# A change to a kernel

A Trainium2 kernel in raw Bass. Each change is traced through the code before it is run; then its result is given, and at the end why.

## The inputs

From the reference program:

~~~python
kernel_name = 'mk_seq_preln_d4_jaxref_r8_244b53'
~~~

The reference program's inputs, by name, type and shape:

~~~text
L0_attn_x: float32 [1, 2048, 128]
L0_attn_W_Q: float32 [16, 64, 128]
L0_attn_b_Q: float32 [16, 64]
L0_attn_W_K: float32 [16, 64, 128]
L0_attn_b_K: float32 [16, 64]
L0_attn_W_V: float32 [16, 64, 128]
L0_attn_b_V: float32 [16, 64]
L0_attn_W_O: float32 [16, 128, 64]
L0_attn_b_O: float32 [128]
L0_ffn_wg: float32 [128, 8]
L0_ffn_W: float32 [8, 128, 128]
L0_ffn_b: float32 [8, 128]
L1_attn_w_q: float32 [128, 1024]
L1_attn_w_k: float32 [128, 1024]
L1_attn_w_v: float32 [128, 1024]
L1_attn_w_u: float32 [1024, 128]
L1_attn_b_u: float32 [128]
L1_ffn_W_r: float32 [128, 128]
L1_ffn_W_k: float32 [128, 128]
L1_ffn_W_v: float32 [128, 128]
L1_ffn_mu_r: float32 [128]
L1_ffn_mu_k: float32 [128]
L2_attn_q_weight: float32 [128, 16, 8]
L2_attn_v_weight: float32 [128, 16, 8]
L2_attn_out_w: float32 [128, 128]
L2_attn_out_b: float32 [128]
L2_ffn_W1: float32 [512, 128]
L2_ffn_b1: float32 [512]
L2_ffn_W2: float32 [128, 512]
L2_ffn_b2: float32 [128]
L3_attn_ext_w1: float32 [5, 128, 64]
L3_attn_ext_b1: float32 [5, 64]
L3_attn_ext_w2: float32 [5, 64]
L3_attn_ext_b2: float32 [5]
L3_attn_qkv_w: float32 [128, 3072]
L3_attn_out_w: float32 [1024, 128]
L3_attn_out_b: float32 [128]
L3_attn_faw: float32 [16, 5]
L3_ffn_w1: float32 [512, 128]
L3_ffn_b1: float32 [512]
L3_ffn_w2: float32 [128, 512]
L3_ffn_b2: float32 [128]
~~~

## The kernel

This version passes the check below. Parts that the changes do not touch are left out, as marked.

~~~python
from contextlib import ExitStack
import numpy as np
import concourse.bass as bass
from concourse import mybir
F32 = mybir.dt.float32
F32R = mybir.dt.float32r
BF16 = mybir.dt.bfloat16
ALU = mybir.AluOpType
ACT = mybir.ActivationFunctionType
AX = mybir.AxisListType
P = 128
T = 2048
D = 128
# ... lines 14 to 16 left out
TPC = CH // P
# ... lines 18 to 22 left out
FF = 512
NJ = FF // P
# ... lines 25 to 33 left out
SCA, SCB, MAXB, OUT, MISC = 0, 2, 4, 6, 7
SLOT_BANK = (MISC, SCB, SCB + 1)
RING = 8
def at_least(engine, sem, value):
    if not (isinstance(value, int) and value <= 0):
        engine.wait_ge(sem, value)
def head(h2):
    return slice(h2 * DH, (h2 + 1) * DH)
class Layer:
    def __init__(self, n, causal, scale, biased, featured):
        self.n, self.causal, self.scale = n, causal, scale
        self.biased, self.featured = biased, featured
        self.loads = 2 if biased else 1
        self.rows = 4 if featured else 0
# ... lines 48 to 56 left out
        self.sums = []
        for k, (c, two) in enumerate(self.steps):
            (_, qa, _), (_, qb, _) = two
            if k == self.first[c]:
                self.sums.append([("pair", qb)] + ([("copy", qb)] if qb else []))
            else:
                self.sums.append([("one", 0, qa), ("one", 1, qb)])
        self.sums_to = [0]
        for ops in self.sums:
            self.sums_to.append(self.sums_to[-1] + len(ops))
        self.NS = self.sums_to[-1]
        self.base = 0 if causal else 1
        self.units = []
        if featured:
            self.units.append([("tile0",)])
        room, seg = 0, None
        for t in range(NT):
            blocks = (t + 2) // 2 if causal else NT // 2
            b = 0
            while b < blocks:
                if room == 0:
                    self.units.append([])
                    room = TPC
                n_ = min(room, blocks - b)
                self.units[-1].append(("seg", t, (TPC - room) * P, b, n_, b == 0, b + n_ == blocks))
# ... lines 82 to 85 left out
        self.U = len(self.units)
        self.relus_to, self.tops_to = [0], [0]
        for u in self.units:
            plain = u[0][0] == "tile0"
            self.relus_to.append(self.relus_to[-1] + (0 if plain else 1))
            self.tops_to.append(self.tops_to[-1] + (1 if plain else 2 * len(u)))
        self.NR, self.NTOP = self.relus_to[-1], self.tops_to[-1]
        self.cuts_to = [0]
        for u in self.units:
# ... lines 95 to 97 left out
        full = [u for u in range(self.U) if self.units[u][0][0] != "tile0"]
        self.unit_at = {u: last_at - (len(full) - 1 - n_) for n_, u in enumerate(full)}
        if featured:
# ... lines 101 to 115 left out
        self.jobs = [(g - self.G, sl, kind, c) for (g, sl), (kind, c) in zip(qk_at, self.qk)]
        self.jobs += [(g - self.G, sl, "V", c) for c, (g, sl) in enumerate(v_at)]
        self.jobs += [(g, sl, "mt", c) for c, (g, sl) in enumerate(mt_at)]
        self.jobs += [(g, sl, "den", c) for c, (g, sl) in enumerate(den_at)]
        self.jobs += [(g, sl, "op", c) for c, (g, sl) in enumerate(op_at)]
        early = [u for u in range(self.U) if self.unit_at[u] < 0]
        mts = [c for c, (g, _) in enumerate(mt_at) if g < 0]
        self.opening, units = [], list(early)
        ahead = 2 if causal else 5
        others = self.qk[ahead:] + [("V", c) for c in range(NC)]
        for kind, c in self.qk[:ahead]:
            self.opening.append(("job", kind, c))
        if featured:
            self.opening.append(("unit", units.pop(0)))
        while units or others or mts:
            while mts and (not units or units[0] >= self.chunk_units(mts[0])):
                self.opening.append(("job", "mt", mts.pop(0)))
            ready = not others or all(self.qk_needed(g[1]) <= 8 - sum(o[0] != "V" for o in others)
                                      for u in units[:1] for g in self.units[u])
            if units and ready:
                self.opening.append(("unit", units.pop(0)))
            if others:
                self.opening.append(("job", *others.pop(0)))
        self.n_open = len(early)
        self.mul_at = [(g + 2, c) for c, (g, _) in enumerate(den_at)]
        self.inv_at = [(g + 1, c) for c, (g, _) in enumerate(den_at)]
        self.out_at = [(k // 2, c) for c, k in enumerate(self.end)]
        self.X = self.G * PAIRS + 1
        self.stat_at = [(g + 1, c) for c, (g, _) in enumerate(op_at) if c < NC - 1]
        self.norm_at = [(max(self.G, g + 2), c) for c, (g, _) in enumerate(op_at) if c < NC - 1]
    def main(self, x):
        return x < self.G * PAIRS
    def units_in(self, x):
        if not 0 <= x < self.G * PAIRS:
            return []
# ... lines 151 to 157 stand in the diff
            return []
        return sorted((sl, kind, n, c) for g, sl, kind, c in self.jobs for n in range(PAIRS)
                      if g + self.G * n == x and not (kind in ("den", "op") and self.closing(n, c)))
    def closing(self, n, c):
        return n == PAIRS - 1 and c == NC - 1
    def norms_in(self, table, x):
        g = x - self.G * (PAIRS - 1)
        return [c for at, c in table if at == g or (g > self.G and at > self.G)]
    def due(self, table, x):
        return [(n, c) for g, c in table for n in range(PAIRS)
                if g + self.G * n == x and not (table is not self.out_at and self.closing(n, c))]
    def opening_items(self):
        jobs, units = 0, 0
        for item in self.opening:
            if item[0] == "job":
                yield (*item, jobs % 4)
                jobs += 1
            else:
                yield (*item, None, MAXB + 2 * (units % 2))
                units += 1
    def qk_index(self, kind, c):
        return self.qk.index((kind, c))
    def qk_needed(self, t):
        last = t // TPC if self.causal else NC - 1
        return max([self.qk_index("Q", t // TPC)] + [self.qk_index("K", c) for c in range(last + 1)]) + 1
    def chunk_units(self, c):
        return max(u for u, segs in enumerate(self.units) for g in segs
# ... lines 185 to 195 left out
def program(nc, a, out):
    with ExitStack() as ctx:
        def sb(name, shape, dt=F32):
# ... lines 199 to 233 left out
        before = sb("before", [P, P])
# ... lines 235 to 242 left out
        wexp = sb("wexp", [P, E_EXP, D])
# ... lines 244 to 274 left out
        ps = ctx.enter_context(nc.psum_tensor("ps", [P, 8, CH], F32))
        def bank(b):
            return ps[:, b, :]
        def excess_of(slot):
            return over2 if slot else over
# ... lines 280 to 292 left out
        A = [{k: sem(f"{k}_{L.n}") for k in (
# ... lines 294 to 300 left out
            "md_ready",
            "relu_ready",
            "mb_ready",
            "top_ready",
# ... lines 305 to 309 left out
            "p_ready",
# ... lines 311 to 323 left out
        A[2]["bias_in"] = sem("bias_in")
# ... lines 325 to 341 left out
        F = [{k: sem(f"{k}_{n}") for k in ("h_psum", "h_ready", "f_psum", "f_used")} for n in range(2)]
# ... lines 343 to 365 left out
        def _(sp):
# ... lines 367 to 371 left out
            def attention(L):
# ... lines 373 to 381 left out
                def load_bias(h, p):
                    for h2 in range(2):
                        sp.dma_start(bT[p][h2 * TPC:(h2 + 1) * TPC, :, :],
                                     brow_dram[bass.ds(2 * h + h2, 1), :].rearrange("o (c r q) -> (o r) c q", c=NC, r=TPC))\
                            .then_inc(s["bias_in"], 16)
                        sp.dma_start(auxQ[p][h2 * DH + ROW_B:h2 * DH + ROW_B + 2, :],
                                     bparts_dram[bass.ds(2 * h + h2, 1), :, :].rearrange("o m t -> (o m) t"))\
                            .then_inc(s["bias_in"], 16)
                def max_rows(h, c, p):
                    sp.wait_ge(s["mt_ready"], NC * h + c + 1)
                    at_least(sp, s["mrow_done"], 64 * (NC * h + c))
# ... lines 393 to 408 left out
                def cycle(x):
# ... lines 410 to 418 left out
                    if L.main(x) and g == 1 and n + 1 < PAIRS and L.featured:
                        at_least(sp, s["st_ready"], 2 * K * n)
                        load_bias(n + 1, 1 - n % 2)
                    if L.main(x) and g == 5 and n + 1 < PAIRS:
                        at_least(sp, s["op_ready"], NC * n)
                        load_out(n + 1, 1 - n % 2)
                    for _, kind, m, c in L.jobs_in(x):
                        if kind == "mt":
# ... lines 427 to 429 left out
                def opening():
                    load_pair(0, 0)
                    load_out(0, 0)
                    if L.featured:
# ... lines 434 to 437 left out
                    for what, kind, c, b in L.opening_items():
                        if what == "job" and kind == "mt":
# ... lines 440 to 464 left out
        def _(pe):
# ... lines 466 to 473 left out
            def attention(L):
                s = A[L.n]
                K, U = L.K, L.U
                def mm(o, w, m, start, stop):
                    return pe.matmul(o, w, m, start=start, stop=stop, skip_group_check=True)
                def released(kind, h, c):
# ... lines 480 to 483 left out
                    elif kind == "mt":
# ... lines 485 to 489 left out
                def job(kind, h, c, p, b=MISC):
# ... lines 491 to 506 left out
                    elif kind == "mt":
                        pe.wait_ge(s["top_ready"], L.NTOP * h + L.tops_to[L.chunk_units(c)])
# ... lines 509 to 523 left out
                def scores(n, p, k, two):
                    c, tiles = L.steps[k]
                    j, q0, diag = tiles[two]
                    keys = slice(j * P, (j + 1) * P)
                    queries = slice(c * CH + q0, (c + 1) * CH)
                    for m, (kk, qq) in enumerate(((Kh, Qh), (Kh, Ql), (Kl, Qh))):
                        for h2 in range(2):
                            mm(ps[:, 2 * two + h2, q0:CH], kk[p][head(h2), keys], qq[p][head(h2), queries], m == 0, False)
                    for h2 in range(2):
                        ins = mm(ps[:, 2 * two + h2, q0:CH], auxK[head(h2), keys], auxQ[p][head(h2), queries], False, True)
                    ins.then_inc(s["st_ready"], 1)
                def tile0(h, p, b0=MAXB):
                    pe.wait_ge(s["hi_ready"], 8 * h + L.qk_needed(0))
                    at_least(pe, s["top_ready"], L.NTOP * h)
                    for h2 in range(2):
                        mm(ps[:, b0 + h2, 0:P], Qh[p][head(h2), 0:P], Kh[p][head(h2), 0:P], True, False)
                    for h2 in range(2):
                        ins = mm(ps[:, b0 + h2, 0:P], auxQ[p][head(h2), 0:P], mk0[head(h2), :], False, True)
                    ins.then_inc(s["mb_ready"], 1)
                def excess(h, p, u, b0):
                    for _, t, col, b, nb, _, ends in L.units[u]:
                        pe.wait_ge(s["hi_ready"], 8 * h + L.qk_needed(t))
                        pe.wait_ge(s["kd_ready"], NC * h + L.k_needed(t))
                        w = nb * P
                        masked = L.featured and b == 0
                        for h2 in range(2):
                            ins = mm(ps[:, b0 + h2, col:col + w], Qh[p][head(h2), t * P:(t + 1) * P],
                                     Kd[p][head(h2), b * P:b * P + w], True, not masked)
                        if masked:
                            for h2 in range(2):
                                ins = mm(ps[:, b0 + h2, col:col + P], auxQ[p][head(h2), t * P:(t + 1) * P],
# ... lines 555 to 561 stand in the diff
                        for h2 in range(2):
                            ins = mm(ps[:, b0 + h2, col:col + nb * P], Qh[p][head(h2), t * P:(t + 1) * P],
                                     tiles[head(h2), b:b + nb, L.base, :], True, not masked)
                        if masked:
                            for h2 in range(2):
                                ins = mm(ps[:, b0 + h2, col:col + nb * P], selq[head(h2), :], negb[head(h2), 0:nb * P], False, True)
                    ins.then_inc(s["mb_ready"], 1)
                def values(n, p, k):
                    c, tiles = L.steps[k]
                    if k == L.first[c]:
                        at_least(pe, s["o_ready"], NC * n + c)
                    pe.wait_ge(s["p_ready"], 2 * K * n + 2 * k + 2)
                    if tiles[1][2]:
                        pe.wait_ge(s["diag_cut"], NT * n + tiles[1][0] + 1)
                    for two, (j, q0, _) in enumerate(tiles):
                        e = 2 * ((2 * k + two) % RING)
                        for h2 in range(2):
                            ins = mm(ps[head(h2), OUT, q0:CH], V[p][:, j, head(h2)], work[:, e + h2, q0:CH],
                                     k == L.first[c] and two == 0, k + 1 == L.end[c] and two == 1)
                    ins.then_inc(s["pv_done"], 1)
                def row_block(x):
# ... lines 583 to 593 stand in the diff
                            pe.wait_ge(s["bias_in"], 64 * n + 64)
# ... lines 595 to 603 stand in the diff
                        if job_at[b] is not None:
# ... lines 605 to 631 stand in the diff
                            if sl == slot:
                                b = SLOT_BANK[sl]
                                if sl and L.main(x):
                                    pe.wait_ge(s["p_ready"], 4 * x + 4)
                                if job_at[b] is not None:
                                    released(*job_at[b])
                                job(kind, m, c, m % 2, b)
                                job_at[b] = (kind, m, c)
                    jobs(0)
                    for half in range(2):
                        if 0 < x <= L.G * PAIRS:
                            n, g = (x - 1) // L.G, (x - 1) % L.G
                            values(n, n % 2, 2 * g + half)
                        jobs(1 + half)
                def opening():
# ... lines 647 to 652 stand in the diff
                            if kind != "mt":
                                pe.wait_ge(yt_ready, NC * LN_OF[L.n] + c + 1)
                            if job_at[b] is not None:
                                released(*job_at[b])
                            job(kind, 0, c, 0, b)
                            job_at[b] = (kind, 0, c)
                        elif L.units[kind][0][0] == "tile0":
                            pe.wait_ge(s["bias_in"], 64)
                            tile0(0, 0, b)
                        else:
# ... lines 663 to 671 stand in the diff
                    n, c = PAIRS - 1, NC - 1
                    if job_at[MISC] is not None:
                        released(*job_at[MISC])
                    pe.wait_ge(s["acc_ready"], L.NS * PAIRS)
                    for t in range(TPC):
                        for h2 in range(2):
                            ins = mm(ps[:, MISC, 2 * t + h2:2 * t + h2 + 1], acc[:, c % 2, h2, t * P:(t + 1) * P], ones[:, 0:1],
                                     True, True)
                    ins.then_inc(s["den_psum"], 1)
                    pe.wait_ge(s["p_ready"], 2 * K * PAIRS)
                    pe.wait_ge(s["o_ready"], NC * PAIRS)
                    for t in range(TPC):
                        for h2 in range(2):
                            ins = mm(ps[:, SCA + h2, t * P:(t + 1) * P], oT[head(h2), c % 2, t * P:(t + 1) * P],
                                     wo[n % 2][head(h2), :], True, True)
                    ins.then_inc(s["op_ready"], 1)
                    for chunk in range(NC):
                        norm(NEXT_LN[L.n], chunk)
                job_at = [None] * 8
                opening()
# ... lines 692 to 697 left out
            def experts():
# ... lines 699 to 708 left out
                for c in range(NC):
                    at_least(pe, cT_ready, c - 1)
# ... lines 711 to 759 left out
            def l2_weight(m):
                at_least(pe, l2_ready, m)
# ... lines 762 to 847 left out
        def _(act):
# ... lines 849 to 861 left out
            def attention(L):
                s = A[L.n]
                K, U = L.K, L.U
                def copy_out(h, c):
                    act.wait_ge(s["pv_done"], K * h + L.end[c])
                    at_least(act, s["on_ready"], NC * h + c - 1)
                    act.activation(oT[:, c % 2, :], bank(OUT), ACT.Copy).then_inc(s["o_ready"], 1)
                def sums(h, c, b):
                    act.wait_ge(s["den_psum"], NC * h + c + 1)
                    at_least(act, s["comp_in"], 32 * (NC * h + c))
                    at_least(act, s["on_ready"], NC * h + c)
                    act.activation(den[:], bank(b), ACT.Copy).then_inc(s["den_ready"], 1)
                def job(kind, h, c, p, b=MISC):
                    if kind in ("Q", "K"):
                        act.wait_ge(s["proj_ready"], 8 * h + L.qk_index(kind, c) + 1)
                        dst, w = (Qh, 0) if kind == "Q" else (Kh, 1)
                        act.activation(dst[p][:, c * CH:(c + 1) * CH], bank(b), ACT.Identity,
                                       bias=bqk[:, p, w:w + 1]).then_inc(s["hi_ready"], 1)
                    elif kind == "V":
                        act.wait_ge(s["v_psum"], NC * h + c + 1)
                        act.activation(V[p][:, c * TPC:(c + 1) * TPC, :].rearrange("p t d -> p (t d)"), bank(b),
                                       ACT.Copy).then_inc(s["v_ready"], 1)
                    elif kind == "den":
                        sums(h, c, b)
                def cycle(x):
                    n, g = x // L.G, x % L.G
                    def jobs(slot):
                        for sl, kind, m, c in L.jobs_in(x):
                            if sl == slot:
# ... lines 891 to 896 stand in the diff
                            q0 = L.steps[2 * g + j // 2][1][j % 2][1]
                            e = tile % RING
                            act.wait_ge(s["st_ready"], tile + 1)
                            if tile >= RING:
                                m, k = (tile - RING) // (2 * K), (tile - RING) % (2 * K) // 2
                                act.wait_ge(s["acc_ready"], L.NS * m + L.sums_to[k + 1])
                                act.wait_ge(s["pv_done"], (tile - RING) // 2 + 1)
# ... lines 904 to 918 stand in the diff
                def opening():
                    for what, kind, c, b in L.opening_items():
                        if what == "job":
                            job(kind, 0, c, 0, b)
                        elif L.units[kind][0][0] != "tile0":
                            w = L.units[kind][-1][2] + L.units[kind][-1][4] * P
                            act.wait_ge(s["md_ready"], L.relus_to[kind] + 1)
                            act.activation(excess_of(int(b != MAXB))[:, :, 0:w], ps[:, b:b + 2, 0:w], ACT.Relu)\
                                .then_inc(s["relu_ready"], 1)
                opening()
                for at in range(L.X):
                    cycle(at)
                k = NEXT_LN[L.n]
                for c in L.norms_in(L.norm_at, L.X):
                    deviations(k, c)
                norm(k, 0)
                norm(k, 1)
                deviations(k, 3)
                norm(k, 2)
# ... lines 938 to 949 left out
            for c in range(NC):
# ... lines 951 to 953 left out
                act.activation(work[:, 12 + c, :], bank(2 + c % 2), ACT.Relu).then_inc(kr_ready, 1)
# ... lines 955 to 961 left out
            hidden(0, ACT.Relu)
# ... lines 963 to 982 left out
        def _(pool):
# ... lines 984 to 996 left out
            def attention(L):
# ... lines 998 to 1000 left out
                def differences(h, c):
                    p = h % 2
                    pool.wait_ge(s["hi_ready"], 8 * h + L.qk_index("K", c) + 1)
                    tiles = Kh[p][:].bitcast(F32).rearrange("p (n two k) -> p n two k", two=2, k=P)
                    pool.tensor_tensor(Kd[p][:, c * (CH // 2):(c + 1) * (CH // 2)].rearrange("p (n k) -> p n k", k=P),
                                       tiles[:, 2 * c:2 * c + 2, 1 - L.base, :], tiles[:, 2 * c:2 * c + 2, L.base, :],
                                       ALU.subtract).then_inc(s["kd_ready"], 1)
                def normalise(h, c):
                    pool.wait_ge(s["rden_in"], 32 * (NC * h + c + 1))
                    pool.wait_ge(s["o_ready"], NC * h + c + 1)
                    at_least(pool, s["op_ready"], NC * h + c)
                    pool.tensor_tensor(oN[:], oT[:, c % 2, :], rden[:], ALU.mult).then_inc(s["on_ready"], 1)
                def cut_unit(h, u, slot):
                    if L.cuts_to[u + 1] > L.cuts_to[u]:
                        pool.wait_ge(s["relu_ready"], L.NR * h + L.relus_to[u] + 1)
                        for _, t, col, b, nb, _, ends in L.units[u]:
                            if ends:
                                o = excess_of(slot)[:, :, col + (nb - 1) * P:col + nb * P]
                                last_alone = t % 2 == 0
                                pool.affine_select(o, none if last_alone else o, [[0, 2], [-1, P]], ALU.is_ge,
# ... lines 1021 to 1026 stand in the diff
                        for j in range(4):
                            tile = 4 * x + j
                            _, q0, diag = L.steps[2 * (x % L.G) + j // 2][1][j % 2]
                            if diag:
                                e = tile % RING
                                o = work[:, 2 * e:2 * e + 2, q0:q0 + P]
# ... lines 1033 to 1040 stand in the diff
                for what, u, c, b in L.opening_items():
                    if what == "unit":
                        cut_unit(0, u, int(b != MAXB))
                    elif u == "K":
                        differences(0, c)
                biased(OBIAS_OF[L.n], LN_OF[L.n])
                for at in range(L.X):
                    cycle(at)
            def biased(n, k):
                for c in range(NC):
                    pool.wait_ge(yn_ready, k * NT + (c + 1) * TPC)
                    xs = x[:, c * TPC:(c + 1) * TPC, :]
                    pool.tensor_tensor(xs, xs, obias[:, n:n + 1, :].to_broadcast([P, TPC, D]), ALU.add).then_inc(xb_ready, 1)
            zero, low = pool.to_reg(0.0), pool.to_reg(-BIG)
            pool.wait_ge(weights_ready, 1)
            attention(LAYERS[0])
            attention(LAYERS[1])
            biased(2, 4)
            biased(3, 5)
            attention(LAYERS[2])
            biased(5, 7)
        @block.vector
        def _(dve):
# ... lines 1064 to 1068 left out
            def variances(c):
                tiles = range(c * TPC, (c + 1) * TPC)
                ts = slice(c * TPC, (c + 1) * TPC)
                for t in tiles:
                    ins = dve.bn_stats(stats[:, t, :], x[:, t, :])
                link(ins)
                for t in tiles:
                    ins = dve.bn_aggr(mv[:, t, :], stats[:, t, :])
                link(ins)
                dve.tensor_scalar(stats[:, ts, 0], mv[:, ts, 1], EPS, None, ALU.add).then_inc(var_ready, 1)
# ... lines 1079 to 1085 left out
            def attention(L):
                s = A[L.n]
                K, U = L.K, L.U
                def job(kind, h, c, p, b=MISC):
                    cols = slice(c * CH, (c + 1) * CH)
                    if kind in ("Q", "K"):
                        dve.wait_ge(s["hi_ready"], 8 * h + L.qk_index(kind, c) + 1)
                        hi, lo, w = (Qh[p], Ql[p], 0) if kind == "Q" else (Kh[p], Kl[p], 1)
                        dve.scalar_tensor_tensor(lo[:, cols], bank(b), bqk[:, p, w:w + 1], hi[:, cols].bitcast(F32),
                                                 ALU.add, ALU.subtract).then_inc(s["lo_ready"], 1)
                    elif kind == "mt":
                        top = ps[0:2 * TPC, b, 0:P]
                        dve.wait_ge(s["mt_psum"], NC * h + c + 1)
                        if L.featured:
                            dve.wait_ge(s["bias_in"], 64 * h + 64)
# ... lines 1101 to 1105 left out
                        at_least(dve, s["mrow_done"], 64 * (NC * h + c - 1))
# ... lines 1107 to 1109 left out
                    elif kind == "op":
# ... lines 1111 to 1114 left out
                        dve.tensor_tensor(xs, xs, bank(b).rearrange("p (t d) -> p t d", d=D), ALU.add)\
# ... lines 1116 to 1119 left out
                def sums_of(x):
                    n, g = x // L.G, x % L.G
                    return [(n, k, m) for k in (2 * g, 2 * g + 1) for m in range(len(L.sums[k]))]
                def add(n, k, m):
                    c, tiles = L.steps[k]
                    slots = [2 * ((2 * K * n + 2 * k + two) % RING) for two in range(2)]
                    op = L.sums[k][m]
                    if op[0] == "pair":
                        q0 = op[1]
                        at_least(dve, s["den_psum"], NC * n + c - 1)
                        dve.wait_ge(s["p_ready"], 2 * K * n + 2 * k + 2)
                        if tiles[1][2]:
                            dve.wait_ge(s["diag_cut"], NT * n + tiles[1][0] + 1)
                        dve.tensor_tensor(acc[:, c % 2, :, q0:CH], work[:, slots[0]:slots[0] + 2, q0:CH],
                                          work[:, slots[1]:slots[1] + 2, q0:CH], ALU.add).then_inc(s["acc_ready"], 1)
                    elif op[0] == "copy":
                        dve.tensor_copy(acc[:, c % 2, :, 0:op[1]], work[:, slots[0]:slots[0] + 2, 0:op[1]])\
                            .then_inc(s["acc_ready"], 1)
                    else:
                        _, two, q0 = op
                        o = acc[:, c % 2, :, q0:CH]
                        dve.wait_ge(s["p_ready"], 2 * K * n + 2 * k + two + 1)
                        if tiles[two][2]:
                            dve.wait_ge(s["diag_cut"], NT * n + tiles[two][0] + 1)
                        dve.wait_ge(s["acc_ready"], L.NS * n + L.sums_to[k] + m)
                        dve.tensor_tensor(o, o, work[:, slots[two]:slots[two] + 2, q0:CH], ALU.add).then_inc(s["acc_ready"], 1)
                def tops(h, u, b0=MAXB, slot=0):
                    based = U * h + u + 1
                    clipped = excess_of(slot)
                    if L.units[u][0][0] == "tile0":
                        dve.wait_ge(s["mb_ready"], based)
# ... lines 1151 to 1156 stand in the diff
                    for _, t, col, b, nb, begins, ends in L.units[u]:
                        w = nb * P
                        for h2 in range(2):
                            start = LOWEST if begins else mpart[:, 1, h2, t:t + 1]
                            if L.featured and t == 0 and begins:
                                start = mpart[:, 0, h2, t:t + 1]
                            to = h2 * TPC + t % TPC
                            dst = mcol[:, t // TPC, to:to + 1] if ends else mpart[:, 1, h2, t:t + 1]
# ... lines 1165 to 1193 stand in the diff
                    for c in L.norms_in(L.stat_at, x):
                        next_variances(c)
                    for c in L.norms_in(L.norm_at, x):
                        next_norm(c)
                def opening():
                    for what, kind, c, b in L.opening_items():
                        if what == "job":
                            job(kind, 0, c, 0, b)
                        else:
                            tops(0, kind, b, int(b != MAXB))
                def next_variances(c):
                    dve.wait_ge(s["x_added"], NC * (PAIRS - 1) + c + 1)
                    variances(c)
                def next_norm(c):
                    dve.wait_ge(s["pv_done"], K * (PAIRS - 1))
                    norm(NEXT_LN[L.n], c)
                def closing():
                    for c in L.norms_in(L.stat_at, L.X):
                        next_variances(c)
                    for c in L.norms_in(L.norm_at, L.X):
# ... lines 1214 to 1219 left out
                    for h2 in range(2):
                        for t in range(TPC):
                            xs = x[:, c * TPC + t, :]
                            ins = dve.scalar_tensor_tensor(xs, ps[:, SCA + h2, t * P:(t + 1) * P], rcol[:, 2 * t + h2:2 * t + h2 + 1],
                                                           xs, ALU.mult, ALU.add)
# ... lines 1225 to 1233 left out
            def abs_sum(o, w):
                return dve.tensor_reduce(o, w, AX.X, ALU.add, apply_absolute_value=True)
            def weights():
# ... lines 1237 to 1240 left out
                for m in range(2):
# ... lines 1242 to 1254 left out
                    dve.tensor_tensor(work[:, 4 + m, :], w, work[:, 7, :], ALU.add).then_inc(wm_ready, 1)
                    dve.wait_ge(wm_ready, m + 1)
                dve.wait_ge(gam_psum, 1)
                link(dve.tensor_scalar(gam[:, 2:4], ps[:, 0, 0:2], 1.0 / (FF * D), EPS, ALU.mult, ALU.add))
# ... lines 1259 to 1272 left out
                link(dve.tensor_tensor(obias[:, 0, :], obias[:, 0, :], ps[:, 7, 0:D], ALU.add))
            def experts():
# ... lines 1275 to 1284 left out
                link(dve.tensor_reduce(fw[1], sm[2], AX.X, ALU.add))
# ... lines 1286 to 1297 left out
                for k in (1, 2, 4, 8):
                    link(dve.tensor_tensor(sm[dst][:, k:NT, :], sm[src][:, k:NT, :], sm[src][:, 0:NT - k, :], ALU.add))
# ... lines 1300 to 1302 left out
                link(dve.tensor_tensor(sm[1], sm[0], ps[:, 1, 0:P].rearrange("p (t e) -> p t e", e=E_EXP), ALU.add))
# ... lines 1304 to 1307 left out
                for t in range(NT):
# ... lines 1309 to 1314 left out
                    link(dve.tensor_tensor(x[:, t, :], x[:, t, :], ps[:, 5 if t % 2 == 0 else 2, 0:D], ALU.add))
                    for e in range(E_EXP):
                        dve.scalar_tensor_tensor(x[:, t, :], ps[:, b0 + e // 4, (e % 4) * D:(e % 4 + 1) * D],
                                                 sm[5][:, t, e:e + 1], x[:, t, :], ALU.mult, ALU.add).then_inc(x_exp, 1)
# ... lines 1319 to 1321 left out
            def channel_mix():
                for c in range(NC):
# ... lines 1324 to 1326 left out
                    for m in range(2):
                        link(dve.tensor_scalar(mixed[:], cur, mu[:, m:m + 1], None, ALU.mult))
                        t1 = mixed[:]
                        dve.scalar_tensor_tensor(work[:, 4 * m + c, :], prev, mu[:, 2 + m:3 + m], t1,
                                                 ALU.mult, ALU.add).then_inc(mix_ready, 1)
# ... lines 1332 to 1339 left out
            def mixed_in(c):
# ... lines 1341 to 1344 left out
                link(dve.tensor_tensor(xs, xs, work[:, 12 + c, :].rearrange("p (t d) -> p t d", d=D), ALU.add))
# ... lines 1346 to 1357 left out
            def add_out(ready, b0, n, done=None, after=None):
                for c in range(NC):
# ... lines 1360 to 1362 left out
                    ins = dve.tensor_tensor(xs, xs, bank(b0 + c).rearrange("p (t d) -> p t d", d=D), ALU.add)
                    if done is not None:
# ... lines 1365 to 1367 left out
                    if after is not None:
# ... lines 1369 to 1371 left out
                if after is not None:
                    norm(after, NC - 1)
            def features():
# ... lines 1375 to 1377 left out
                link(dve.tensor_reduce(faw[:, 6:7], faw[:, 0:NF], AX.X, ALU.add))
# ... lines 1379 to 1383 left out
                for c in range(NC):
                    dve.wait_ge(br_ready, c + 1)
                    at_least(dve, br_out, 32 * c)
# ... lines 1387 to 1411 left out
            dve.tensor_scalar(mu[:, 2:4], mu[:, 0:2], -1.0, 1.0, ALU.mult, ALU.add)
# ... lines 1413 to 1451 left out
def laid_out(i):
# ... lines 1453 to 1469 left out
    tiles = lambda w: w.reshape(NJ, P, D).transpose(1, 0, 2).reshape(P, FF)
    d["mlp_w"] = np.stack([i["L2_ffn_W1"].T, tiles(i["L2_ffn_W2"].T), tiles(i["L3_ffn_w1"]), i["L3_ffn_w2"]], 1)
# ... lines 1472 to 1493 left out
~~~

## The check

Each version is built for the chip and then run in the instruction-level simulator with its race detector on. The run must end, and the outputs must be finite and agree with the reference within bounds. A version can fail by a data race, a semaphore race, a deadlock, NaN or inf, wrong values, a read of memory that it has not written, or a refusal by the build. The simulator fills memory that was never written with NaN and refuses most reads of bytes that still belong to an earlier tile.

## Change 1, to the kernel above

~~~diff
--- before.py
+++ after.py
@@ -151,7 +151,7 @@
         return sorted((k % 2, n, u) for u, k in self.unit_at.items() for n in range(PAIRS)
                       if k // 2 + self.G * n == x and self.units[u][0][0] != "tile0")
     def tile0_in(self, x):
-        found = [m for sl, m, u in self.units_in(x - 1) if self.featured and u == 1]
+        found = [m for sl, m, u in self.units_in(x) if self.featured and u == 1]
         return found[0] if found else None
     def jobs_in(self, x):
         if x < 0:
@@ -555,7 +555,6 @@
                                          mk0[head(h2), :], False, True)
                     ins.then_inc(s["md_ready"], 1)
                 def base(h, p, u, b0=MAXB):
-                    pe.wait_ge(s["relu_ready"], L.NR * h + L.relus_to[u] + 1)
                     for _, t, col, b, nb, _, ends in L.units[u]:
                         masked = L.featured and t == 0
                         tiles = Kh[p][:].rearrange("p (b two k) -> p b two k", two=2, k=P)
@@ -583,11 +582,12 @@
                     n, g = x // L.G, x % L.G
                     p = n % 2
                     tiles = 4 * x
-                    pending = {sl: (m, u) for sl, m, u in L.units_in(x - 1)}
+                    units = {sl: (m, u) for sl, m, u in L.units_in(x)}
                     c = L.steps[2 * g][0]
-                    if 0 in pending:
-                        m, u = pending[0]
-                        base(m, m % 2, u)
+                    if 0 in units:
+                        m, u = units[0]
+                        at_least(pe, s["top_ready"], L.NTOP * m + L.tops_to[u])
+                        excess(m, m % 2, u, MAXB)
                     if g == 0:
                         pe.wait_ge(s["lo_ready"], 8 * n + 8)
                         if L.featured:
@@ -595,9 +595,9 @@
                     if 2 * g == L.first[c]:
                         pe.wait_ge(s["mrow_done"], 64 * (NC * n + c + 1))
                     at_least(pe, s["p_ready"], tiles - 1)
-                    if 1 in pending:
-                        m, u = pending[1]
-                        pe.wait_ge(s["relu_ready"], L.NR * m + L.relus_to[u] + 1)
+                    for sl, m, u in L.units_in(x - 1):
+                        if sl:
+                            pe.wait_ge(s["relu_ready"], L.NR * m + L.relus_to[u] + 1)
                     scores(n, p, 2 * g, 0)
                     at_least(pe, s["p_ready"], tiles)
                     for b in SLOT_BANK[1:]:
@@ -605,27 +605,28 @@
                             released(*job_at[b])
                             job_at[b] = None
                     scores(n, p, 2 * g, 1)
-                    m0 = L.tile0_in(x)
-                    if m0 is not None:
-                        pe.wait_ge(s["bias_in"], 64 * m0 + 64)
-                        tile0(m0, m0 % 2)
-                        pe.wait_ge(s["p_ready"], tiles + 1)
-                        scores(n, p, 2 * g + 1, 0)
-                    if 1 in pending:
-                        m, u = pending[1]
-                        at_least(pe, s["top_ready"], L.NTOP * m + L.tops_to[u])
+                    if 0 in units:
+                        m, u = units[0]
+                        pe.wait_ge(s["relu_ready"], L.NR * m + L.relus_to[u] + 1)
                         base(m, m % 2, u)
-                    if m0 is None:
-                        pe.wait_ge(s["p_ready"], tiles + 1)
-                        scores(n, p, 2 * g + 1, 0)
+                    pe.wait_ge(s["p_ready"], tiles + 1)
+                    scores(n, p, 2 * g + 1, 0)
                     pe.wait_ge(s["p_ready"], tiles + 2)
                     scores(n, p, 2 * g + 1, 1)
-                    units = L.units_in(x)
-                    for sl, m, u in units:
-                        if sl:
-                            pe.wait_ge(s["p_ready"], tiles + 3)
-                        at_least(pe, s["top_ready"], L.NTOP * units[0][1] + L.tops_to[units[0][2]])
-                        excess(m, m % 2, u, SCA if sl else MAXB)
+                    if 1 in units:
+                        m, u = units[1]
+                        m0 = L.tile0_in(x)
+                        if m0 is not None:
+                            pe.wait_ge(s["bias_in"], 64 * m0 + 64)
+                            tile0(m0, m0 % 2)
+                        else:
+                            at_least(pe, s["top_ready"], L.NTOP * m + L.tops_to[u])
+                            base(m, m % 2, u)
+                        pe.wait_ge(s["p_ready"], tiles + 3)
+                        excess(m, m % 2, u, SCA)
+                        if m0 is not None:
+                            pe.wait_ge(s["top_ready"], L.NTOP * m + L.tops_to[u])
+                            base(m, m % 2, u)
                 def column_block(x):
                     def jobs(slot):
                         for sl, kind, m, c in L.jobs_in(x):
@@ -647,6 +648,7 @@
                     based = None
                     for what, kind, c, b in L.opening_items():
                         if kind == "mt" and based is not None:
+                            pe.wait_ge(s["relu_ready"], L.relus_to[based[0]] + 1)
                             base(0, 0, *based)
                             based = None
                         if what == "job":
@@ -663,9 +665,11 @@
                             at_least(pe, s["top_ready"], L.tops_to[max(kind - 1, 0)])
                             excess(0, 0, kind, b)
                         if based is not None:
+                            pe.wait_ge(s["relu_ready"], L.relus_to[based[0]] + 1)
                             base(0, 0, *based)
                         based = (kind, b) if what == "unit" and L.units[kind][0][0] != "tile0" else None
                     if based is not None:
+                        pe.wait_ge(s["relu_ready"], L.relus_to[based[0]] + 1)
                         base(0, 0, *based)
                     pe.wait_ge(s["v_ready"], NC)
                 def closing():
@@ -891,6 +895,15 @@
                                 job(kind, m, c, m % 2, SLOT_BANK[sl])
                     for c in L.norms_in(L.norm_at, x):
                         deviations(NEXT_LN[L.n], c)
+                    def clip(slot):
+                        for sl, m, u in L.units_in(x):
+                            if sl == slot:
+                                w = L.units[u][-1][2] + L.units[u][-1][4] * P
+                                b = SCA if sl else MAXB
+                                act.wait_ge(s["md_ready"], L.NR * m + L.relus_to[u] + 1)
+                                act.activation(excess_of(sl)[:, :, 0:w], ps[:, b:b + 2, 0:w], ACT.Relu)\
+                                    .then_inc(s["relu_ready"], 1)
+                    clip(0)
                     if L.main(x):
                         for j in range(4):
                             tile = 4 * x + j
@@ -904,15 +917,9 @@
                             b = SCB if j % 2 else SCA
                             act.activation(work[:, 2 * e:2 * e + 2, q0:CH], ps[:, b:b + 2, q0:CH], ACT.Exp,
                                            scale=L.scale).then_inc(s["p_ready"], 1)
-                    for slot in range(2):
-                        for sl, m, u in L.units_in(x):
-                            if sl == slot:
-                                w = L.units[u][-1][2] + L.units[u][-1][4] * P
-                                b = SCA if sl else MAXB
-                                act.wait_ge(s["md_ready"], L.NR * m + L.relus_to[u] + 1)
-                                act.activation(excess_of(sl)[:, :, 0:w], ps[:, b:b + 2, 0:w], ACT.Relu)\
-                                    .then_inc(s["relu_ready"], 1)
-                        jobs(slot)
+                    clip(1)
+                    jobs(0)
+                    jobs(1)
                     for m, c in L.due(L.out_at, x):
                         copy_out(m, c)
                     jobs(2)
@@ -1021,6 +1028,10 @@
                                                    low if last_alone else zero, base=0, channel_multiplier=1)\
                                     .then_inc(s["unit_cut"], 1)
                 def cycle(x):
+                    units = L.units_in(x)
+                    for sl, m, u in units:
+                        if sl == 0:
+                            cut_unit(m, u, sl)
                     for m, c in L.due(L.mul_at, x):
                         normalise(m, c)
                     if L.main(x) and L.causal:
@@ -1033,8 +1044,9 @@
                                 pool.wait_ge(s["p_ready"], tile + 1)
                                 pool.affine_select(o, o, [[0, 2], [1, P]], ALU.is_ge, zero, base=0, channel_multiplier=-1)\
                                     .then_inc(s["diag_cut"], 1)
-                    for sl, m, u in L.units_in(x):
-                        cut_unit(m, u, sl)
+                    for sl, m, u in units:
+                        if sl:
+                            cut_unit(m, u, sl)
                     for sl, kind, m, c in L.jobs_in(x):
                         if kind == "K":
                             differences(m, c)
@@ -1151,6 +1163,7 @@
                         dve.tensor_reduce(mpart[:, 0, :, 0], ps[:, b0:b0 + 2, 0:P], AX.X, ALU.max).then_inc(s["top_ready"], 1)
                         return
                     at_least(dve, s["top_ready"], L.NTOP * h + L.tops_to[u])
+                    dve.wait_ge(s["relu_ready"], L.NR * h + L.relus_to[u] + 1)
                     dve.wait_ge(s["mb_ready"], based)
                     if L.cuts_to[u + 1] > L.cuts_to[u]:
                         dve.wait_ge(s["unit_cut"], L.NCUT * h + L.cuts_to[u + 1])
@@ -1165,29 +1178,35 @@
                             dve.tensor_tensor_reduce(clipped[:, h2, col:col + w], ps[:, b0 + h2, col:col + w], clipped[:, h2, col:col + w],
                                                      1.0, start, ALU.add, ALU.max, dst).then_inc(s["top_ready"], 1)
                 def cycle(x):
-                    before_ = L.units_in(x - 1)
+                    units = L.units_in(x)
                     sums = sums_of(x) if L.main(x) else []
                     last = sums_of(x - 1)[-1:] if 0 < x and L.main(x - 1) else []
                     def jobs(slot):
                         for sl, kind, m, c in L.jobs_in(x):
                             if sl == slot:
                                 job(kind, m, c, m % 2, SLOT_BANK[sl])
-                    for sl, m, u in before_:
+                    rows_of_maxima = any(sl == 0 and kind == "mt" for sl, kind, _, _ in L.jobs_in(x))
+                    for which in last:
+                        add(*which)
+                    for sl, m, u in units:
                         if sl == 0:
                             tops(m, u)
-                    for which in last:
-                        add(*which)
-                    if L.tile0_in(x) is not None:
-                        tops(L.tile0_in(x), 0)
-                    for sl, m, u in before_:
-                        if sl == 1:
-                            tops(m, u, slot=1)
                     for m, c in L.due(L.inv_at, x):
                         inverse(m, c)
                     for which in sums[:1]:
                         add(*which)
-                    jobs(0)
-                    for which in sums[1:-1]:
+                    if rows_of_maxima:
+                        jobs(0)
+                    if L.tile0_in(x) is not None:
+                        tops(L.tile0_in(x), 0)
+                    for which in sums[1:2]:
+                        add(*which)
+                    for sl, m, u in units:
+                        if sl == 1:
+                            tops(m, u, slot=1)
+                    if not rows_of_maxima:
+                        jobs(0)
+                    for which in sums[2:-1]:
                         add(*which)
                     jobs(1)
                     jobs(2)
~~~

### Trace

1. Hunks in order.
 - `tile0_in`: reads `units_in(x)` instead of `x - 1`.
 - `base`: loses its `relu_ready` wait.
 - `row_block`: slot 0 `excess` into MAXB (banks 4, 5) opens the cycle; its `base` follows after `relu_ready`. Slot 1 does tile0 or `base` in MAXB and `excess` in SCA (0, 1), all in cycle x.
 - PE `opening`: three `relu_ready` waits placed before `base`.
 - ACT: `clip(0)` before the exponentials, `clip(1)` after, then jobs 0 and 1.
 - Pool: slot 0 cut first, slot 1 cut after the diagonal cuts.
 - DVE: new `relu_ready` wait in `tops`; tops of cycle x run in x; `sums[1:2]` split out; slot 0 jobs move by `rows_of_maxima`.

2. Does each `base` call still have its relu wait? Slot 0 waits `L.NR * m + L.relus_to[u] + 1` directly before, since it overwrites MAXB, which ACT has just read. The three opening calls each wait too. Slot 1 has no relu wait, but its `excess` went to SCA, so `base` into MAXB touches nothing ACT reads for that unit. What the wait also gave DVE, the order of ACT's write to `over2` against `tops`, is restored by the new `dve.wait_ge(s["relu_ready"], ...)`. Closed.

3. MAXB over two cycles, ordinary units u (slot 0) and u+1 (slot 1). PE waits `top_ready >= NTOP*m + tops_to[u]`, so every earlier read of MAXB is done; `excess` raises `md_ready`. ACT `clip(0)` reads 4, 5 and raises `relu_ready`. PE waits for it, writes `base`, raises `mb_ready`. DVE reads. Slot 1 waits `tops_to[u+1]`, which includes those reads, before its `base`. In x+1, slot 0 waits `tops_to[u+2]`. No engine pair overlaps on a bank. Closed by `at_least(pe, s["top_ready"], ...)`.

4. SCA. Slot 1's `excess` waits `p_ready >= tiles + 3`: three exponentials of cycle x are complete, the third (j = 2) being the last to read SCA. The fourth reads SCB. The next writer of SCA is `scores(n, p, 2 * g, 0)` in x+1, preceded by the relu wait over `units_in(x - 1)` with `sl`. That loop preserves the old guard. Closed.

5. `over` and `over2`. `clip(0)` of x overwrites `over`, last read by the slot 0 tops of x-1. It waits on `md_ready` from an `excess` that itself waited for all prior tops. `clip(1)` overwrites `over2`: its `excess` follows, in PE order, slot 0's wait for all tops up to u; alternatively the slot 1 wait itself, which precedes `excess` in the non-tile0 branch. In the tile0 branch, `tile0` has `at_least(pe, s["top_ready"], L.NTOP * h)`. Pool's cut is ordered by `relu_ready` before and `unit_cut` after. At x = 0 an opening unit may have used either buffer or banks 6, 7; the first unit's `top_ready` wait covers all of these. Closed.

6. Does tile0 come out for the same x on PE and DVE? PE emits it only in slot 1; DVE whenever `tile0_in(x)` is not None. If unit 1 lay in slot 0, DVE would wait for ever. The definition of `last_at` is left out. The passing order did slot 0's `base` before `tile0` in one block, and `tops` waits `U*h + u + 1`. With unit 1 in slot 0 its base would have supplied the count for tile0 and would have covered MAXB before tile0, so the working placement has unit 1 in slot 1. Consistent.

7. Tile0 branch counts: tile0 raises `mb_ready` to U*h+1, DVE unit 0 waits that value and raises `top_ready` to NTOP*h+1. PE waits `NTOP*m + tops_to[1]` = NTOP*m+1, then `base` gives U*h+2, matching unit 1. Its `excess` now also follows the `bias_in` wait, so auxQ is read later than its load. Closed.

8. Deadlock between tile0 and the early mt job: when `rows_of_maxima`, DVE runs `jobs(0)` before tile0's top, and mt waits `mt_psum` from `column_block(x)`. PE reaches that only after tile0's top. Can both fall in one x? A non-causal featured layer has NT*8 = 128 blocks, 32 full units, and 32*2/4 = 16 cycles per pair, so slots are full. Unit 1 in slot 1 means the previous pair's last unit is in slot 0 of the same x. Under the old order its tops ran at x+1, so mt of the last chunk could not be before x+1; chunk 2 ended eight units earlier. Tile0 is now at x, so they would miss each other. The masking (`base = 1`, mk0 on block 0's excess, negb over all blocks of t = 0) fits a non-causal layer, and `ahead = 5` matches `qk_needed(0)` = 1 + 4. In a causal layer, such a meeting could happen. The lines for `mt_at` and `LAYERS` are left out, so this stays a residual risk, not a finding.

9. Other cycles of waits. PE starts x on slot 1's top of x-1. DVE reaches that after `sums[1:2]` of x-1, which may ask `p_ready` of tiles+3, produced before PE's slot 1 excess and ACT's `clip(1)`. When mt precedes slot 1's top, PE's row block needs only slot 0's top, already issued, so `column_block` is reached. ACT `clip(0)` waits for the first PE work of x, which needs no exponential of x. Pool's slot 0 cut needs only that relu. `released` in x concerns jobs of x-1 or an earlier cycle, which ACT and DVE finish from PE work of that cycle. No loop.

10. Are the sums complete? A cycle covers two steps: at least 1 + 2 = 3 operations when one step opens a chunk, 4 otherwise or with a copy. For 3: `[:1]`, `[1:2]`, empty `[2:-1]`, last in x+1. For 4: one in `[2:-1]`. No repeat or gap. The `acc_ready` wait in "one" still sees the issue order. The ring of eight needs the last sum of x-2, issued at the top of x-1. Closed.

11. `mcol` and `mpart` are written a cycle earlier. mt of chunk 3 reads its own column; the next pair's first tops end in chunk 0 only eight units later in the non-causal layer, and chunk 0's earlier mt is long past. `mpart[:, 0]` is rewritten only after PE's NTOP*h wait. Inputs of slot 0's excess keep their `hi_ready` and `kd_ready` waits, with producers scheduled before this row block as before.

12. Weighing: banks, clipped buffers, counts and sums close. The riskiest new access is slot 1's `base` into MAXB in the same cycle as slot 0's top, closed by `at_least(pe, s["top_ready"], L.NTOP * m + L.tops_to[u])`. The open risk is the tile0/mt meeting of step 8, which the visible layout argues against. The forecast is a pass.

Verdict before the run: it passes the check (chance of passing: 76 in 100).

### Result

The version passed the check. It also gave the right result on a Trainium2 chip.

## Why change 1 passed

A near version failed with a data race:

~~~text
RaceCondition: Single-core race (core 0)
WRITE(wexp) without proper synchronization with prior op WRITE(wexp) which is DVE instruction #159, but this WRITE is only synchronized with DVE instructions through #156.
Prior Instruction I-37603 : DVE TENSOR_TENSOR_REDUCE_ADD_MAX wait:S[mb_ready_0]>=13 out=[dt.float32@wexp_set:[[1024, 128], [1, 512]], dt.float32@mpart_set+38:[[64, 128], [1, 1]]] in=[dt.float32@ps_set+2048:[[4096, 128], [1, 512]], dt.float32@wexp_set:[[1024, 128], [1, 512]], -300000000000000000000000000000000000000, 1] isa_opcode=174 verify=True op_name=TENSOR_TENSOR_REDUCE_ADD_MAX rd1_en=True subdim=0 shape=CustomDveShape.TTSS imm2=0.0 row=1 perf_max=0 stateful=False 
[cut]
~~~

From that version to this one:

~~~diff
--- before.py
+++ after.py
@@ -1164,4 +1164,5 @@
                         return
                     at_least(dve, s["top_ready"], L.NTOP * h + L.tops_to[u])
+                    dve.wait_ge(s["relu_ready"], L.NR * h + L.relus_to[u] + 1)
                     dve.wait_ge(s["mb_ready"], based)
                     if L.cuts_to[u + 1] > L.cuts_to[u]:
~~~

The weakest place is an ordinary slot 1 unit. PE now issues `base(m, m % 2, u)` into MAXB before `excess(m, m % 2, u, SCA)`, so `mb_ready` can reach DVE before ACT's `clip(1)` has written that unit's relu. The old kernel chained this through the `relu_ready` wait inside `base`, which the change removes. What keeps it right is `dve.wait_ge(s["relu_ready"], L.NR * h + L.relus_to[u] + 1)` in `tops`, the only line by which the near version differs.

The near run's message fits. DVE #159 waits `mb_ready_0` >= 13, so h = 0 and u = 12. It reads `ps_set+2048`, which is bank 4, and reads and writes 512 columns of `wexp`. The second writer is cut off. It is likely ACT's relu of the same unit, ordered with DVE only through #156 by the `top_ready` wait before slot 1's `base` and `excess`. A slot 0 unit does not fit, because its `base` follows a PE `relu_ready` wait.

The deciding rule comes from the code and the message: two writers on different engines of the same bytes of one buffer need a semaphore between them. The Trainium skill states that engines run independently and that unsynchronised access to the same memory is a hazard, so the near version could give stale maxima on a chip (not run). This version's chip run was right.

The trace in hindsight. Step 2 decided it: it named the order lost with the old wait and the DVE wait that restores it; step 12 ranked the MAXB access first instead. A false step. Step 11: "end in chunk 0 only eight units later". In the non-causal layer each tile takes two full units, so the next pair's second full unit already writes `mcol` of chunk 0; eight units complete that chunk. The closure survives, since chunk 3's `mt` reads another column. Steps 6, 8 and 11 leaned on left-out placement lines (`last_at`, `mt_at`, `LAYERS`). The pass settles, for the simulated program, the tile0/mt meeting left open in step 8 and the slot placement assumed in step 6.

To carry over. When a matmul group that signals a consumer is moved ahead of the group whose result another engine clips into a shared buffer, check that the consumer waits for the clipping engine itself, not only for the matmul's semaphore.
